# A change to a kernel

A Trainium2 kernel in raw Bass. Each change is traced through the code before it is run; then its result is given, and at the end why.

## The inputs

From the reference program:

~~~python
kernel_name = 'mk_seq_preln_d1_jaxref_r4_96f8ed'
_drawn_inputs = setup_inputs
def setup_inputs(seed: int=0):
    np.random.seed(seed)
    _w = jnp.asarray
    def _L0_attn_setup():
        import jax, jax.numpy as jnp
        import numpy as np
        B, T, D = (2, 512, 256)
        H = 16
        HD = D // H
        WINDOW = 128
        N_GLOBAL = 1
        SCALE = 1.0 / np.sqrt(HD)
        def _attend_mask(T):
            idx = jnp.arange(T)
            dist = jnp.abs(idx[:, None] - idx[None, :])
            attend = dist <= WINDOW
            glb = idx < N_GLOBAL
            attend = attend | glb[:, None] | glb[None, :]
            return attend
        key = jax.random.key(seed)
        ks = jax.random.split(key, 5)
        scale_w = 1.0 / np.sqrt(D)
        return {'x': jax.random.normal(ks[0], (B, T, D), dtype=jnp.float32), 'Wq': jax.random.normal(ks[1], (D, D), dtype=jnp.float32) * scale_w, 'Wk': jax.random.normal(ks[2], (D, D), dtype=jnp.float32) * scale_w, 'Wv': jax.random.normal(ks[3], (D, D), dtype=jnp.float32) * scale_w, 'Wo': jax.random.normal(ks[4], (D, D), dtype=jnp.float32) * scale_w}
    _L0_attn_in = _L0_attn_setup()
    def _L0_ffn_setup():
        import jax, jax.numpy as jnp
        import numpy as np
        def _bitlinear(x, w_latent):
            scale = jax.lax.stop_gradient(jnp.clip(jnp.mean(jnp.abs(w_latent), axis=1, keepdims=True), 1e-05, None))
            tern = jnp.clip(jnp.round(w_latent / scale), -1.0, 1.0)
            w = w_latent + jax.lax.stop_gradient(tern - w_latent)
            return x @ (w * scale).T
        key = jax.random.key(seed)
        ks = jax.random.split(key, 6)
        dim, hidden, rank = (256, 1024, 16)
        B, S = (4, 1024)
        x = jax.random.normal(ks[0], (B, S, dim), dtype=jnp.float32)
        w_fc = 0.02 * jax.random.normal(ks[1], (hidden, dim), dtype=jnp.float32)
        w_proj = 0.02 * jax.random.normal(ks[2], (dim, hidden), dtype=jnp.float32)
        u = 0.02 * jax.random.normal(ks[3], (hidden, rank), dtype=jnp.float32)
        v = 0.02 * jax.random.normal(ks[4], (rank, dim), dtype=jnp.float32)
        fast_b = jax.random.normal(ks[5], (rank, rank), dtype=jnp.float32)
        gate = jnp.float32(0.05)
        return {'x': x, 'fast_b': fast_b, 'w_fc': w_fc, 'w_proj': w_proj, 'u': u, 'v': v, 'gate': gate}
    _L0_ffn_in = _L0_ffn_setup()
    _d = {'L0_attn_x': _L0_attn_in['x'], 'L0_attn_Wq': _L0_attn_in['Wq'], 'L0_attn_Wk': _L0_attn_in['Wk'], 'L0_attn_Wv': _L0_attn_in['Wv'], 'L0_attn_Wo': _L0_attn_in['Wo'], 'L0_ffn_fast_b': _L0_ffn_in['fast_b'], 'L0_ffn_w_fc': _L0_ffn_in['w_fc'], 'L0_ffn_w_proj': _L0_ffn_in['w_proj'], 'L0_ffn_u': _L0_ffn_in['u'], 'L0_ffn_v': _L0_ffn_in['v'], 'L0_ffn_gate': _L0_ffn_in['gate']}
    _x0 = _d['L0_attn_x']
    _d['L0_attn_x'] = jax.random.normal(jax.random.fold_in(jax.random.key(seed), 1), (4, 2048, 256), dtype=_x0.dtype)
    del _x0
    return _d
def setup_inputs(seed=0):
    import zlib
    import numpy as np
    out = dict(_drawn_inputs(seed))
    spreads = {}
    factors = {'L0_ffn_fast_b': 8.0, 'L0_ffn_u': 8.0, 'L0_ffn_v': 8.0}
    for name, (base, spread) in spreads.items():
        noise = np.random.default_rng([zlib.crc32(name.encode()), seed]).standard_normal(out[name].shape)
        drawn = base * np.exp(spread * noise) if base else spread * noise
        out[name] = jnp.asarray(drawn.astype(out[name].dtype))
    for name, factor in factors.items():
        out[name] = (out[name] * factor).astype(out[name].dtype)
    return out
~~~

## The kernel

This version passes the check below. Parts that the changes do not touch are left out, as marked.

~~~python
from contextlib import ExitStack
import numpy as np
import concourse.bass as bass
from concourse import mybir
ACT = mybir.ActivationFunctionType
ALU = mybir.AluOpType
AX = mybir.AxisListType
F32 = mybir.dt.float32
F32R = mybir.dt.float32r
BF16 = mybir.dt.bfloat16
P = 128
B, T, D = 4, 2048, 256
H, HD = 16, 16
# ... lines 14 to 16 left out
N = B * T
KT = D // P
GT = 512
TB = GT // P
G = N // GT
GB = T // GT
VW = HD + 1
VROW = H * VW
EPS = 1e-5
QSCALE = 1.0 / float(np.sqrt(HD))
# ... lines 27 to 34 left out
SLOT_ROWS = SLOTS * HD
SHIFT_ROWS = 3
NQ = 4
UPG = H // NQ
UNITS = G * UPG
# ... lines 40 to 46 left out
class Group:
    def __init__(self, g):
        self.g, self.par, self.half = g, g % 2, g // 2
        self.ring, self.turn = g % 4, g // 4
        self.batch, self.of_batch = g // GB, g % GB
def wait(eng, sem, value):
    if value > 0:
# ... lines 54 to 60 stand in the diff
    pool.affine_select(out=tile, in_=tile, compare_op=ALU.is_equal, fill=0.0, base=0,
                       pattern=[[-1, P]], channel_multiplier=1).then_inc(sem, 1)
class Norm:
    def __init__(self, nc, ctx, name, outer=None, powers=0):
        self.powers = powers
        def sb(n, shape):
            return ctx.enter_context(nc.sbuf_tensor(f"{name}_{n}", shape, F32))
        self.name = name
        self.stats = sb("stats", [P, TB, 6])
        self.mv = sb("meanvar", [P, 2, TB, 2])
        self.ve = sb("var_eps", [P, 2, TB])
        self.sd = sb("stddev", [P, 2, TB])
        self.r0 = sb("rstd_first", [P, TB])
# ... lines 74 to 81 stand in the diff
            ins = v.bn_stats(self.stats[:, t, :], x[:, t, :])
        ins.then_inc(self.s_step, 1)
        v.wait_ge(self.s_step, base + 1)
        for t in range(TB):
            ins = v.bn_aggr(self.mv[:, par, t, :], self.stats[:, t, :])
        ins.then_inc(self.s_step, 1)
        v.wait_ge(self.s_step, base + 2)
        v.tensor_scalar(self.ve[:, par, :], self.mv[:, par, :, 1], EPS, None, ALU.add).then_inc(self.s_step, 1)
    def root(self, a, q):
        a.wait_ge(self.s_step, q.g * 3 + 3)
        a.activation(self.sd[:, q.par, :], self.ve[:, q.par, :], ACT.Sqrt).then_inc(self.s_sd, 1)
    def rstd(self, v, q):
        par, base = q.par, q.g * 5
        v.wait_ge(self.s_sd, q.g + 1 - self.powers)
        v.reciprocal(self.r0[:], self.sd[:, par, :]).then_inc(self.s_back, 1)
        v.wait_ge(self.s_back, base + 1)
        v.tensor_tensor(self.t0[:], self.ve[:, par, :], self.r0[:], ALU.mult).then_inc(self.s_back, 1)
        v.wait_ge(self.s_back, base + 2)
        v.tensor_tensor(self.t0[:], self.t0[:], self.r0[:], ALU.mult).then_inc(self.s_back, 1)
        v.wait_ge(self.s_back, base + 3)
        v.tensor_scalar(self.t0[:], self.t0[:], -0.5, 1.5, ALU.mult, ALU.add).then_inc(self.s_back, 1)
        v.wait_ge(self.s_back, base + 4)
        v.tensor_tensor(self.rs[:, par], self.t0[:], self.r0[:], ALU.mult).then_inc(self.s_back, 1)
    def power(self, pool, q):
        pool.memset(self.exponent[:], -0.5).then_inc(self.s_power, 1)
        pool.wait_ge(self.s_power, 1)
        pool.wait_ge(self.s_step, q.g * 3 + 3)
        pool.tensor_tensor(self.r0[:], self.ve[:, q.par, :], self.exponent[:], ALU.pow).then_inc(self.s_power, 1)
    def rstd_power(self, v, q):
        ve = self.ve[:, q.par, :]
        for step, out in enumerate((self.r0[:], self.rs[:, q.par])):
            v.wait_ge(self.s_power, 4 * step + 2)
            v.tensor_tensor(self.t0[:], ve, self.r0[:], ALU.mult).then_inc(self.s_power, 1)
            v.wait_ge(self.s_power, 4 * step + 3)
            v.tensor_tensor(self.t0[:], self.t0[:], self.r0[:], ALU.mult).then_inc(self.s_power, 1)
            v.wait_ge(self.s_power, 4 * step + 4)
            v.tensor_scalar(self.t0[:], self.t0[:], -0.5, 1.5, ALU.mult, ALU.add).then_inc(self.s_power, 1)
            v.wait_ge(self.s_power, 4 * step + 5)
            ins = v.tensor_tensor(out, self.t0[:], self.r0[:], ALU.mult)
# ... lines 121 to 126 stand in the diff
        for t in blocks:
            ins = v.tensor_scalar(xn[:, t, :], x[:, t, :], self.mv[:, par, t, 0:1], self.rs[:, par, t:t + 1],
                                  ALU.subtract, ALU.mult)
        if TB - 1 in blocks:
            ins.then_inc(self.s_scaled, 1)
# ... lines 132 to 136 left out
        ins = pe.matmul(out, lhs_lo[k], rhs_hi[k], start=False, stop=(k == n - 1))
# ... lines 138 to 148 left out
def stage_project(nc, x, attn_w, q_dram, k_dram, va_dram, o_dram, weights):
    NB, QR, VS = T // P, 32, VROW + VW
    with ExitStack() as ctx:
        def sb(name, shape, dt=F32):
            return ctx.enter_context(nc.sbuf_tensor(f"p_{name}", shape, dt))
        def sem(name):
            return ctx.enter_context(nc.semaphore(f"p_{name}"))
        xb = sb("x", [P, 4, TB, D])
        xn = sb("xn", [P, 2, TB, D])
        xt_hi = sb("xt_hi", [P, 2, KT, GT], F32R)
        ident = sb("ident", [P, P])
        w_in = sb("w_in", [P, 3, KT, D])
        wt_hi = sb("wt_hi", [P, 2, KT, D], F32R)
        wt_lo = sb("wt_lo", [P, 2, KT, D], F32R)
        wv_hi = sb("wv_hi", [P, B, KT, D + H], F32R)
        wv_lo = sb("wv_lo", [P, B, KT, D + H], F32R)
        wq_t = sb("wq_t", [P, KT, D])
        x0, x0n = sb("x0", [B, D]), sb("x0n", [B, D])
        x0_stats, x0_mv = sb("x0_stats", [B, 6]), sb("x0_meanvar", [B, 2])
        x0_ve, x0_sd, x0_r0 = sb("x0_var_eps", [B, 1]), sb("x0_stddev", [B, 1]), sb("x0_rstd_first", [B, 1])
        x0_t0, x0_rs = sb("x0_newton", [B, 1]), sb("x0_rstd", [B, 1])
        x0_t = sb("x0_t", [P, KT, B])
        head_of = sb("head_of", [P, KT, H])
        q0 = sb("q0", [P, KT, B])
        q0_d = sb("q0_diag", [P, KT, B, H])
# ... lines 174 to 179 left out
        own = sb("own", [P, H, VW])
        seq_of = sb("seq_of", [P, B])
        ones = sb("ones", [P, P])
        m_tok, m_neg, m_diag = sb("m_tok", [P, B * H]), sb("m_neg", [B * H, 1]), sb("m_diag", [B * H, B * H])
        w0 = sb("w0", [P, B, NB, H])
        rden = sb("rden", [P, 1])
        picked = sb("picked", [P, H, VW])
# ... lines 187 to 193 stand in the diff
        s_w, s_id, s_ones = sem("weights_in"), sem("ident"), sem("ones")
        s_wt, s_whi, s_wlo = sem("w_turned"), sem("w_hi"), sem("w_lo")
        s_x0, s_x0v, s_x0sd, s_x0pe = sem("x0_in"), sem("x0_vector"), sem("x0_sd"), sem("x0_tensor")
        s_chi, s_clo = sem("c_hi"), sem("c_lo")
        s_x = [sem(f"x_in{i}") for i in range(4)]
        s_t, s_hi, s_lo = sem("turned"), sem("xt_hi"), sem("xt_lo")
# ... lines 200 to 204 left out
        s_mask = sem("mask")
# ... lines 206 to 210 left out
        s0_of = v_of[:, :, :, VROW:VROW + H]
        LN, LT, LP = 1, 2, 3
# ... lines 213 to 219 left out
        block = ctx.enter_context(nc.Block())
        @block.sync
        def _(sp):
            sp.dma_start(x0[:], x[:, 0:1, :].rearrange("b a d -> (b a) d")).then_inc(s_x0, DMA)
            for w in range(3):
                sp.dma_start(w_in[:, w], attn_w[w].rearrange("(m p) k -> p m k", p=P)).then_inc(s_w, DMA)
            def body(at):
                if q := at(0):
                    wait(sp, norm.s_scaled, q.g - 4 + 1)
                    sp.dma_start(xb[:, q.ring], x_v[bass.ds(q.g, 1)].rearrange("a p t d -> (a p) t d")
                                 ).then_inc(s_x[q.ring], DMA)
                    weights.load(sp, q.g)
                if q := at(LP):
                    for m in range(KT):
                        rows = q_dram[bass.ds(q.g, 1), 2 * m:2 * m + 2].rearrange("a i d s h t -> (a i d) s h t")
                        for part, done in ((HIGH, s_high), (MID, s_mid), (LOW, s_low)):
                            sp.wait_ge(done, q.g * 4 + m + 1)
                            sp.dma_start(rows[:, PLACE[0][part]], q_parts[:, q.par, m, PLACE[0][part]]
                                         ).then_inc(s_qout[q.par], DMA)
                    for m in range(KT):
                        rows = k_dram[bass.ds(q.g, 1), 2 * m:2 * m + 2].rearrange("a i d s h t -> (a i d) s h t")
                        sp.wait_ge(s_gap, q.g * KT + m + 1)
                        for place in range(PARTS):
                            sp.dma_start(rows[:, place], k_parts[:, q.par, m, place]).then_inc(s_kout[q.par], DMA)
                    sp.wait_ge(s_vout, q.g * TB + TB)
                    sp.dma_start(va_dram[bass.ds(q.g * GT, GT), :].rearrange("(t p) n -> p t n", p=P),
                                 va[:, bass.ds(q.g * TB, TB), 0:VROW]).then_inc(s_vstored, DMA)
            sweep(body, LP)
            for par in range(2):
                sp.wait_ge(s_qout[par], DMA * STORES * (G // 2))
                sp.wait_ge(s_kout[par], DMA * STORES * (G // 2))
            sp.wait_ge(s_vstored, DMA * G)
# ... lines 252 to 255 left out
        def _(pool):
            identity(pool, ident[:], s_id)
            count = [s_mask, 0]
            for k in range(KT):
                block_mask(pool, head_of[:, k, :], H, HD, k * P, count, QSCALE)
            pool.memset(va[:, :, 0:VROW].rearrange("p n (h e) -> p n h e", e=VW)[:, :, :, HD:VW], 1.0
# ... lines 262 to 265 left out
            pool.wait_ge(s_one, 1)
            pool.memset(own[:], 0.0).then_inc(s_mask, 1)
            pool.wait_ge(s_mask, count[1] + 1)
            for b in range(B):
                pool.affine_select(out=own[:], in_=own[:], compare_op=ALU.not_equal, fill=1.0, base=-QR * b,
# ... lines 271 to 279 stand in the diff
                        pool.tensor_tensor(part_of(q, u, LOW), rest[:, u, :].rearrange("p (n e) -> p n e", e=P),
                                           part_of(q, u, MID), ALU.subtract).then_inc(s_low, 1)
                        if u < KT:
                            continue
                        m = u - KT
                        keys = k_parts[:, q.par, m].rearrange("p s (n e) -> p s n e", e=KPITCH)
                        pool.wait_ge(s_low, q.g * 4 + u + 1)
                        if q.of_batch == 0:
                            wait(pool, s_gap, (q.g - 1) * KT + m + 1)
                            pool.tensor_tensor(key0[:, m, :], keys[:, :, 0, 1], one[:], ALU.mult).then_inc(s_key0, 1)
                            pool.wait_ge(s_key0, q.batch * KT + m + 1)
                        pool.tensor_tensor(keys[:, :, :, 0], key0[:, m, :].unsqueeze(2).broadcast_to([P, PARTS, TB]),
                                           one[:].unsqueeze(2).broadcast_to([P, PARTS, TB]), ALU.mult
                                           ).then_inc(s_gap, 1)
            sweep(body, LP)
        @block.tensor
        def _(pe):
            pe.wait_ge(s_id, 2)
            for w in range(3):
# ... lines 299 to 305 stand in the diff
            for k in range(KT):
                ins = pe.transpose(x0_bank[:, k * B:(k + 1) * B], x0n[:, k * P:k * P + P], ident[0:B, 0:B])
            ins.then_inc(s_x0pe, 1)
            pe.wait_ge(s_x0v, 10)
            pe.wait_ge(s_whi, 1)
            for m in range(KT):
                for k in range(KT):
# ... lines 313 to 326 stand in the diff
                def turn():
                    if q := at(LT):
                        pe.wait_ge(norm.s_scaled, q.g + 1)
                        for k in range(KT):
                            wait(pe, s_lo, (q.g - 1) * KT + k + 1)
                            for t in range(TB):
                                ins = pe.transpose(t_bank[k][:, t * P:t * P + P],
                                                   xn[:, q.par, t, k * P:k * P + P], ident[:])
                            ins.then_inc(s_t, 1)
                q = at(LP)
                if q:
                    pe.wait_ge(s_lo, q.g * KT + KT)
                    xh = [xt_hi[:, q.par, k, :] for k in range(KT)]
                    xl = [xt_lo[:, q.par, k, :] for k in range(KT)]
                for u in range(2 * KT):
                    if u == KT + 1:
# ... lines 343 to 358 stand in the diff
            weights.pe_w1(pe, 0)
            pe.wait_ge(s_rv, 1)
            pe.transpose(turn_bank[0:B * H, 0:P], m_tok[:], ident[:]).then_inc(s_rpe, 1)
            weights.pe_w1(pe, 1)
            pe.wait_ge(s_rv, 3)
            pe.matmul(over_bank[:, 0:B * H], ones[0:B * H, :], m_diag[:], start=True, stop=True).then_inc(s_rpe, 1)
            pe.wait_ge(s_rexp, 1)
            for n in range(NB):
                for b in range(B):
                    ins = pe.matmul(sum_bank[QR * b:QR * b + H, 0:VROW], w0[:, b, n, :], v_of[:, b, n, 0:VROW],
# ... lines 369 to 379 left out
                weights.pe_w2(pe, n)
            weights.pe_mag(pe)
            pe.wait_ge(s_rv, 7)
            pe.matmul(total_bank[0:B, 0:VROW], seq_of[:], picked[:].rearrange("p h e -> p (h e)"),
# ... lines 384 to 408 stand in the diff
                    act.wait_ge(s_rest, q.g * 4 + u + 1)
                    act.activation(part_of(q, u, MID), rest[:, u, :].rearrange("p (n e) -> p n e", e=P), ACT.Copy
                                   ).then_inc(s_mid, 1)
                for u in range(2 * KT):
                    if q:
# ... lines 414 to 416 left out
                        act.activation(part_of(q, u, HIGH), blocks(qk_bank[u]), ACT.Copy,
                                       scale=QSCALE if u < KT else 1.0).then_inc(s_high, 1)
                    if u == KT and (t := at(LT)):
                        wait(act, s_v, (t.g - 2) * TB + TB)
                        for k in range(KT):
                            act.wait_ge(s_t, t.g * KT + k + 1)
                            act.activation(xt_hi[:, t.par, k, :], t_bank[k][:], ACT.Copy).then_inc(s_hi, 1)
                    if q and u:
                        mid(u - 1)
                    if u == 2 and (t := at(LN)):
                        norm.root(act, t)
                if q:
                    if q.g == 0:
                        act.wait_ge(s_ones, 1)
                    for t in range(TB):
                        if t == 2:
                            mid(2 * KT - 1)
                        act.wait_ge(s_v, q.g * TB + t + 1)
                        act.activation(va[:, bass.ds(q.g * TB + t, 1), :].rearrange("p a (h e) -> p (a h) e", e=VW)
# ... lines 436 to 442 stand in the diff
            act.wait_ge(s_rv, 4)
            act.activation(w0[:].rearrange("p b n h -> p (b n h)"), w0[:].rearrange("p b n h -> p (b n h)"), ACT.Exp
                           ).then_inc(s_rexp, 1)
            weights.act_w1(act, 2)
# ... lines 447 to 453 left out
        def _(dve):
            dve.memset(ones[:], 1.0)
            dve.wait_ge(s_x0, DMA)
            dve.bn_stats(x0_stats[:], x0[:]).then_inc(s_x0v, 1)
            dve.wait_ge(s_x0v, 1)
            dve.bn_aggr(x0_mv[:], x0_stats[:]).then_inc(s_x0v, 1)
            dve.wait_ge(s_x0v, 2)
            dve.tensor_scalar(x0_ve[:], x0_mv[:, 1:2], EPS, None, ALU.add).then_inc(s_x0v, 1)
            dve.wait_ge(s_x0sd, 1)
            dve.reciprocal(x0_r0[:], x0_sd[:]).then_inc(s_x0v, 1)
            dve.wait_ge(s_x0v, 4)
            dve.tensor_tensor(x0_t0[:], x0_ve[:], x0_r0[:], ALU.mult).then_inc(s_x0v, 1)
            dve.wait_ge(s_x0v, 5)
            dve.tensor_tensor(x0_t0[:], x0_t0[:], x0_r0[:], ALU.mult).then_inc(s_x0v, 1)
            dve.wait_ge(s_x0v, 6)
            dve.tensor_scalar(x0_t0[:], x0_t0[:], -0.5, 1.5, ALU.mult, ALU.add).then_inc(s_x0v, 1)
            dve.wait_ge(s_x0v, 7)
# ... lines 471 to 501 stand in the diff
                    if q:
                        dve.wait_ge(s_high, q.g * 4 + u + 1)
                        wait(dve, s_low, (q.g - 1) * 4 + u + 1)
                        out = rest[:, u, :].rearrange("p (n e) -> p n e", e=P)
                        if u < KT:
                            ins = dve.scalar_tensor_tensor(out=rest[:, u, :], in0=qk_bank[u][:], scalar=QSCALE,
                                                           in1=q_parts[:, q.par, u, PLACE[0][HIGH], :],
                                                           op0=ALU.mult, op1=ALU.subtract)
                        else:
                            ins = dve.tensor_tensor(out, blocks(qk_bank[u]), part_of(q, u, HIGH), ALU.subtract)
                        ins.then_inc(s_rest, 1)
                    if q and u == 2:
                        weights.dve_part(dve, 2 * q.g)
                    if u == KT and (t := at(LT)):
                        for k in range(KT):
# ... lines 517 to 530 stand in the diff
            dve.wait_ge(s_rpe, 1)
            dve.tensor_reduce(m_neg[:], turn_bank[0:B * H, 0:P], AX.X, ALU.max, negate=True).then_inc(s_rv, 1)
            dve.wait_ge(s_rv, 2)
            dve.tensor_scalar(m_diag[:], ident[0:B * H, 0:B * H], m_neg[:, 0:1], None, ALU.mult).then_inc(s_rv, 1)
            dve.wait_ge(s_rpe, 2)
            for b in range(B):
                ins = dve.tensor_tensor(w0[:, b], s0_of[:, b],
                                        over_bank[:, b * H:(b + 1) * H].unsqueeze(1).broadcast_to([P, NB, H]), ALU.add)
            ins.then_inc(s_rv, 1)
            weights.dve_low(dve)
            for n in range((2 * G - weights.TERN2) // 2, 4 * KT):
                weights.dve_ternary2(dve, n)
            dve.wait_ge(s_rpe, 3)
            dve.wait_ge(s_mask, MASKS)
            dve.reciprocal(rden[:], sum_bank[:, HD:VW]).then_inc(s_rv, 1)
            dve.wait_ge(s_rv, 5)
            dve.scalar_tensor_tensor(out=picked[:].rearrange("p h e -> p (h e)"), in0=sum_bank[:, 0:VROW],
                                     scalar=rden[:, 0:1], in1=own[:].rearrange("p h e -> p (h e)"),
                                     op0=ALU.mult, op1=ALU.mult).then_inc(s_rv, 2)
            dve.wait_ge(s_rpe, 4)
            dve.tensor_copy(row[:], total_bank[0:B, 0:VROW].rearrange("b (h e) -> b h e", h=H)[:, :, 0:HD]
# ... lines 552 to 559 left out
def march(body, lags):
    for i in range(UNITS + lags):
        body(lambda lag, i=i: Unit(i - lag) if 0 <= i - lag < UNITS else None)
SCORE_TILES = ((0, 0, 1, 0, 3), (0, 3, 4, 3, 1),
# ... lines 564 to 570 left out
TILES = NQ * TB
# ... lines 572 to 585 left out
class Weights:
    def __init__(self, nc, outer, wo, fast_b, w_fc, w_proj, u, v, gate):
        def sem(name):
            return outer.enter_context(nc.semaphore(f"w_{name}"))
        with ExitStack() as place:
            def sb(name, shape, dt=F32R):
                return place.enter_context(nc.sbuf_tensor(f"w_{name}", shape, dt))
# ... lines 593 to 602 left out
    def keep(self, nc, ctx):
        ctx.enter_context(nc.sbuf_tensor("w_place", [P, self.words], F32))
    def begin(self, nc, ctx, ident, ones, ring):
        def sb(name, shape, dt=F32):
            return ctx.enter_context(nc.sbuf_tensor(f"z_{name}", shape, dt))
        self.nc, self.ident, self.ones, self.ring = nc, ident, ones, ring
# ... lines 609 to 636 left out
    def dve_part(self, dve, i):
# ... lines 638 to 642 left out
        elif i == self.U:
            dve.wait_ge(self.s_dve, self.DONE1)
            dve.wait_ge(self.s_in, self.SMALL * DMA)
            dve.tensor_tensor(self.u_div[:], self.u_in[:], self.inv1[:].unsqueeze(2).broadcast_to([P, MH, RANK]),
                              ALU.mult).then_inc(self.s_u, 1)
# ... lines 648 to 678 left out
    def dve_scales(self, dve, mag, half, nhalf, width, sums, start):
        dve.wait_ge(self.s_dve, start + sums)
        dve.tensor_scalar(mag[:], mag[:], 1.0 / width, 1e-5, ALU.mult, ALU.max).then_inc(self.s_dve, 1)
        dve.wait_ge(self.s_dve, start + sums + 1)
        dve.tensor_scalar(half[:], mag[:], 0.5, None, ALU.mult)
        dve.tensor_scalar(nhalf[:], mag[:], -0.5, None, ALU.mult).then_inc(self.s_dve, 1)
    DONE1, DONE2 = 7, 7 + KT + 2
    def dve_ternary(self, dve, w, half, nhalf, done, n):
# ... lines 687 to 691 left out
        dve.tensor_tensor(self.below[:], w, nhalf.broadcast_to([P, D]), ALU.is_lt).then_inc(self.s_low, 1)
# ... lines 693 to 695 left out
    def dve_low(self, dve):
# ... lines 697 to 701 left out
        dve.tensor_scalar(self.v_low[:], self.ring[1][:, 0:KT * RANK].rearrange("p (k r) -> p k r", k=KT),
                          self.gate_c[:, 0:1], None, ALU.mult).then_inc(self.s_lo, 1)
# ... lines 704 to 710 left out
        dve.tensor_tensor(self.v_t[:, :, 0, 32:32 + RANK], self.v_low[:],
                          self.v_t[:, :, 0, 0:RANK].bitcast(F32), ALU.subtract).then_inc(self.s_lo, 1)
        dve.wait_ge(self.s_pc, 1)
        dve.tensor_tensor(self.wo_lo[:].rearrange("p k n -> p (k n)"), self.ring[0][:],
                          self.wo_hi[:].bitcast(F32).rearrange("p k n -> p (k n)"), ALU.subtract).then_inc(self.s_lo, 1)
# ... lines 716 to 760 left out
    def act_wo(self, act):
        act.wait_ge(self.s_pt, 1)
        act.activation(self.wo_hi[:].rearrange("p k n -> p (k n)"), self.ring[0][:], ACT.Copy).then_inc(self.s_pc, 1)
    def act_w1(self, act, n):
        k, c = n // 2, n % 2 * GT
        act.wait_ge(self.s_pt, 3 + n)
        act.activation(self.w1_t[:, k, c:c + GT], self.ring[(2 + n) % 4][:], ACT.Copy).then_inc(self.s_pc, 1)
    def act_u(self, act, n):
        act.wait_ge(self.s_pt, 7 + n)
        act.activation(self.u_t[:, n * GT:(n + 1) * GT], self.ring[2 + n][:], ACT.Copy).then_inc(self.s_pc, 1)
# ... lines 771 to 774 left out
    def act_mag(self, act):
        act.wait_ge(self.s_pt, 13)
        act.activation(self.mag_row[:], self.ring[0][:], ACT.Copy).then_inc(self.s_pc, 1)
class Shared:
    def __init__(self, nc, ctx):
        def sb(name, shape, dt=F32):
            return ctx.enter_context(nc.sbuf_tensor(f"e_{name}", shape, dt))
        def sem(name):
            return ctx.enter_context(nc.semaphore(f"e_{name}"))
        self.nc = nc
        with ExitStack() as place:
            def over(name, shape, dt=F32):
                return place.enter_context(nc.sbuf_tensor(f"f_{name}", shape, dt))
# ... lines 788 to 815 left out
        self.banks = [psum[:, i, :] for i in range(8)]
# ... lines 817 to 828 left out
    def act_sums_read(self, act, u):
# ... lines 830 to 832 left out
        act.activation(self.turned[:, u.upar],
                       self.turn[TURN_OF_S % TURN_BANKS][:].rearrange("p (t h e) -> p t h e", t=TB, h=NQ)
                       [:, :, :, 0:VW], ACT.Copy).then_inc(self.s_s_read, 1)
# ... lines 836 to 838 left out
def stage_attend(nc, outer, block, q_dram, k_dram, va_dram, o_dram, sh, feed):
    with ExitStack() as ctx:
        def sb(name, shape, dt=F32):
            return ctx.enter_context(nc.sbuf_tensor(f"a_{name}", shape, dt))
        def sem(name):
            return outer.enter_context(nc.semaphore(f"a_{name}"))
# ... lines 845 to 854 left out
        shift = sb("shift", [TILES, 2, SHIFT_ROWS, P], BF16)
# ... lines 856 to 883 left out
        def _(sp):
            def body(at):
                if u := at(0):
# ... lines 887 to 891 left out
                    for which, src, dst in places:
                        src = src.rearrange("a d s h t -> (a d) s h t")
                        sp.dma_start(dst[0:PARTS * HD], src.rearrange("d s h t -> (d s) h t")).then_inc(landed, DMA)
# ... lines 895 to 897 left out
                if u := at(L_SHIFT):
                    if u.n < Q_BUFS:
                        sp.wait_ge(s_zero, u.n + 1)
                    for part, ready in ((HIGH, s_high), (MID, s_mid), (LOW, s_low)):
                        sp.wait_ge(ready, u.n + 1)
                        row = qw[u.q][SLOT_ROWS + part:SLOT_ROWS + part + 1, :, :]
                        sp.dma_start(row.rearrange("s h (t q) -> s (h t) q", q=P),
                                     shift[:, u.upar, part, :]).then_inc(s_row[u.upar], DMA)
# ... lines 906 to 930 left out
        def _(pool):
# ... lines 932 to 959 left out
            def body(at):
# ... lines 961 to 1008 left out
        def _(pe):
            pe.wait_ge(s_init, 3)
            pe.wait_ge(s_pool, 2)
            def body(at):
# ... lines 1013 to 1069 left out
                def sum_block(o):
# ... lines 1071 to 1078 left out
                    if in_group(up.gi, kb):
                        third, col, _, qb, m = [x for x in SCORE_TILES if x[2] == kb][0]
# ... lines 1081 to 1111 left out
        def _(act):
            def body(at):
                us, um, uo = at(L_SCORE), at(L_SHIFT), at(L_OUT)
                if uo:
                    act.wait_ge(s_sum, uo.n + 1)
                    wait(act, s_s, uo.n - 1)
                    act.activation(sums[:, uo.upar, :], sum_bank[:], ACT.Copy).then_inc(s_sumout, 1)
                if um:
                    act.wait_ge(s_m, um.n + 1)
                    wait(act, s_row[um.upar], um.uhalf * DMA * SHIFT_ROWS)
                    act.activation(shift[:, um.upar, HIGH, :], turn[TURN_OF_M % TURN_BANKS][0:TILES, 0:P], ACT.Copy,
                                   scale=-1.0).then_inc(s_high, 1)
                if uo and uo.n == UNITS - 2:
                    feed.act_o_high(act, Group(1))
                for c in range(CHUNKS):
                    if us:
                        act.wait_ge(s_score, us.n * CHUNKS + c + 1)
                        if c == 0:
                            wait(act, s_sum, us.n - 1)
                        act.activation(pe_w[:, us.upar, c * CHUNK:(c + 1) * CHUNK], score[c % 2][:], ACT.Exp
                                       ).then_inc(s_exp, 1)
                    if uo and c == 0 and uo.n < UNITS - 1:
                        sh.act_sums_read(act, uo)
                    if um and c == 1:
                        act.wait_ge(s_rest, um.n + 1)
                        act.activation(shift[:, um.upar, MID, :], rest[:], ACT.Copy).then_inc(s_mid, 1)
                    if um and c == 4:
                        act.wait_ge(s_d0, um.n + 1)
                        wait(act, s_den, um.n + 1 - P0_BUFS)
                        act.activation(p0[:, um.p0].rearrange("p h t -> p (h t)"), d0[:, um.upar, :], ACT.Exp
                                       ).then_inc(s_p0, 1)
                if uo and uo.n == UNITS - 2:
                    feed.act_norm_high(act, Group(0))
            march(body, L_OUT)
        @block.vector
        def _(dve):
# ... lines 1148 to 1154 left out
            def body(at):
# ... lines 1156 to 1190 left out
class Feed:
    def __init__(self, nc, ctx, x, o_dram, sh, weights, out):
        def sem(name):
            return ctx.enter_context(nc.semaphore(f"f_{name}"))
        self.sh, self.w = sh, weights
        self.scaled = ctx.enter_context(nc.sbuf_tensor("f_scaled", [P, 2, 2 * D], F32))
        self.norm = Norm(nc, ctx, "n2", powers=1)
        banks = sh.banks
# ... lines 1199 to 1388 left out
def stage_feed(block, feed):
    sh, norm = feed.sh, feed.norm
# ... lines 1391 to 1395 left out
    def _(sp):
# ... lines 1397 to 1400 left out
        def body(at):
            if q := at(LB):
                feed.store(sp, q)
            if q := at(-1):
                feed.load_o(sp, q)
                feed.load_x(sp, q)
                if q.g == 4:
                    feed.store_attention(sp)
# ... lines 1409 to 1412 left out
    def _(pool):
# ... lines 1414 to 1417 left out
    def _(pe):
        def body(at):
            qa, qx, qf = at(0), at(LX), at(LF)
            if qf:
                feed.pe_low_rank(pe, qf)
                feed.pe_ternary(pe, qf, 0)
                feed.pe_ternary(pe, qf, 1)
                if qf.g == 0:
                    sh.pe_sums_turned(pe, Unit(UNITS - 1))
                feed.pe_low(pe, qf, 0)
                feed.pe_low(pe, qf, 1)
            if qa:
                feed.pe_turn_o(pe, qa, qf)
            if qf:
                for j in range(2, MH):
                    feed.pe_ternary(pe, qf, j)
                    feed.pe_low(pe, qf, j)
                    if j >= 3:
                        feed.pe_output(pe, qf, j - 3)
            if qx:
                feed.pe_turn_norm(pe, qx)
            if qf:
                feed.pe_output(pe, qf, MH - 3)
            if qa:
                feed.pe_attention(pe, qa)
            if qf:
                feed.pe_output(pe, qf, MH - 2)
                feed.pe_output(pe, qf, MH - 1)
        steps(body)
    @block.scalar
    def _(act):
        def body(at):
            qa, qx, qf = at(0), at(LX), at(LF)
            if qf:
                feed.act_z_high(act, qf)
                if qf.g == 0:
                    sh.act_sums_read(act, Unit(UNITS - 1))
            for j in range(MH):
                if qf:
                    feed.act_squares(act, qf, j)
                if j == 1 and qx:
                    norm.root(act, qx)
                if j == 2 and qa:
                    feed.act_o_high(act, qa)
            if qx:
                feed.act_norm_high(act, qx)
        steps(body)
    @block.vector
    def _(dve):
        def body(at):
            qa, qx, qf, qb = at(0), at(LX), at(LF), at(LB)
            if qb:
                feed.dve_scaled(dve, qb)
            if qf:
                feed.dve_z_low(dve, qf)
            if qb:
                feed.dve_final(dve, qb)
            if qx:
                feed.dve_front(dve, qx)
            if qf and qf.g == 0:
                sh.dve_denominators(dve, Unit(UNITS - 1))
            for j in range(MH):
                if qf:
                    feed.dve_square_low(dve, qf, j)
                if j == 1 and qx:
                    norm.rstd(dve, qx)
                if j == 2 and qa:
                    feed.dve_o_low(dve, qa)
                if j in (3, 4) and qx:
                    feed.dve_scale(dve, qx, range((j - 3) * 2, (j - 3) * 2 + 2))
            if qx:
                feed.dve_norm_low(dve, qx)
            if qa:
                feed.dve_x1(dve, qa)
# ... lines 1492 to 1523 left out
~~~

## The check

Each version is built for the chip and then run in the instruction-level simulator with its race detector on. The run must end, and the outputs must be finite and agree with the reference within bounds. A version can fail by a data race, a semaphore race, a deadlock, NaN or inf, wrong values, a read of memory that it has not written, or a refusal by the build. The simulator fills memory that was never written with NaN and refuses most reads of bytes that still belong to an earlier tile.

## Change 1, to the kernel above

~~~diff
--- before.py
+++ after.py
@@ -54,7 +54,9 @@
         eng.wait_ge(sem, value)
 def sweep(body, lags):
     for i in range(G + lags):
-        body(lambda lag, i=i: Group(i - lag) if 0 <= i - lag < G else None)
+        step(body, i)
+def step(body, i):
+    body(lambda lag: Group(i - lag) if 0 <= i - lag < G else None)
 def identity(pool, tile, sem):
     pool.memset(tile, 1.0).then_inc(sem, 1)
     pool.wait_ge(sem, 1)
@@ -74,8 +76,9 @@
         self.t0 = sb("newton", [P, TB])
         self.rs = sb("rstd", [P, 2, TB])
         self.exponent = sb("exponent", [P, TB])
-        self.s_step, self.s_sd, self.s_back, self.s_scaled, self.s_power = (
-            (outer or ctx).enter_context(nc.semaphore(f"{name}_{n}")) for n in ("step", "sd", "back", "scaled", "power"))
+        self.shift = sb("shift", [P, 2, TB])
+        self.s_step, self.s_sd, self.s_back, self.s_shift, self.s_scaled, self.s_power = (
+            (outer or ctx).enter_context(nc.semaphore(f"{name}_{n}")) for n in ("step", "sd", "back", "shift", "scaled", "power"))
     def front(self, v, x, q):
         par, base = q.par, q.g * 3
         for t in range(TB):
@@ -121,6 +124,16 @@
             if step == 0:
                 ins.then_inc(self.s_power, 1)
         ins.then_inc(self.s_back, 5)
+    def shifts(self, v, q):
+        v.wait_ge(self.s_back, q.g * 5 + 5)
+        v.scalar_tensor_tensor(out=self.shift[:, q.par], in0=self.mv[:, q.par, :, 0], scalar=-1.0,
+                               in1=self.rs[:, q.par], op0=ALU.mult, op1=ALU.mult).then_inc(self.s_shift, 1)
+    def scale_act(self, a, x, xn, q):
+        a.wait_ge(self.s_shift, q.g + 1)
+        for t in range(TB):
+            ins = a.activation(xn[:, t, :], x[:, t, :], ACT.Identity, bias=self.shift[:, q.par, t:t + 1],
+                               scale=self.rs[:, q.par, t:t + 1])
+        ins.then_inc(self.s_scaled, 1)
     def scale(self, v, x, xn, q, blocks):
         par = q.par
         v.wait_ge(self.s_back, q.g * 5 + 5)
@@ -187,7 +200,8 @@
         row = sb("row", [B, H, HD])
         banks = [ctx.enter_context(nc.psum_tensor(f"p_bank{i}", [P, GT], F32)) for i in range(8)]
         t_bank, qk_bank, v_bank = banks[0:2], banks[2:6], banks[6:8]
-        x0_bank, c_bank = banks[3], banks[4]
+        w_bank, x0_bank = (banks[2], banks[4], banks[6]), banks[7]
+        c_bank = x0_bank[:, P:2 * P]
         turn_bank, over_bank, sum_bank, total_bank = banks[0], banks[1], banks[2], banks[3]
         norm = Norm(nc, ctx, "n1")
         weights.begin(nc, ctx, ident, ones, (qk_bank[2], qk_bank[3], v_bank[0], v_bank[1]))
@@ -271,9 +285,6 @@
                                    pattern=[[-1, H], [0, VW]], channel_multiplier=1).then_inc(s_mask, 1)
                 pool.wait_ge(s_mask, count[1] + 2 + b)
             def body(at):
-                if q := at(LT):
-                    wait(pool, s_t, (q.g - 2) * KT + KT)
-                    norm.scale(pool, xb[:, q.ring], xn[:, q.par], q, range(TB))
                 if q := at(LP):
                     for u in range(2 * KT):
                         pool.wait_ge(s_mid, q.g * 4 + u + 1)
@@ -299,7 +310,7 @@
                 pe.wait_ge(s_w, 3 * DMA)
                 for k in range(KT):
                     for m in range(KT):
-                        ins = pe.transpose(banks[w][:, k * D + m * P:k * D + m * P + P],
+                        ins = pe.transpose(w_bank[w][:, k * D + m * P:k * D + m * P + P],
                                            w_in[:, w, m, k * P:k * P + P], ident[:])
                 ins.then_inc(s_wt, 1)
             pe.wait_ge(s_x0v, 9)
@@ -313,14 +324,6 @@
                     ins = pe.matmul(x0_bank[:, (KT + m) * B:(KT + m + 1) * B], wq_t[:, k, m * P:m * P + P],
                                     x0_t[:, k, :], start=(k == 0), stop=(k == KT - 1))
             ins.then_inc(s_x0pe, 1)
-            pe.wait_ge(s_x0v, 12)
-            for k in range(KT):
-                for m in range(KT):
-                    ins = pe.matmul(c_bank[:, k * B * H:(k + 1) * B * H], w_in[:, 1, m, k * P:k * P + P],
-                                    q0_d[:, m].rearrange("p b h -> p (b h)"), start=(m == 0), stop=(m == KT - 1))
-            ins.then_inc(s_x0pe, 1)
-            pe.wait_ge(s_wlo, 3)
-            pe.wait_ge(s_clo, 1)
             def wv(tile, q):
                 return [tile[:, bass.ds(q.batch, 1), k, :].rearrange("p a n -> p (a n)") for k in range(KT)]
             def body(at):
@@ -343,16 +346,30 @@
                         turn()
                     if q:
                         w, m = u // KT, (u % KT) * P
+                        if q.g == 0 and u % KT == 0:
+                            pe.wait_ge(s_wlo, w + 1)
                         wait(pe, s_rest, (q.g - 1) * 4 + u + 1)
                         three_pass(pe, qk_bank[u][:], [wt_hi[:, w, k, m:m + P] for k in range(KT)],
                                    [wt_lo[:, w, k, m:m + P] for k in range(KT)], xh, xl).then_inc(s_qk, 1)
                 if q:
+                    if q.g == 0:
+                        pe.wait_ge(s_wlo, 3)
+                        pe.wait_ge(s_clo, 1)
                     for t in range(TB):
                         wait(pe, s_vout, q.g * TB + t - 1)
                         cut = slice(t * P, (t + 1) * P)
                         three_pass(pe, v_bank[t % 2][:, 0:D + H], [a[:, cut] for a in xh], [a[:, cut] for a in xl],
                                    wv(wv_hi, q), wv(wv_lo, q)).then_inc(s_v, 1)
-            sweep(body, LP)
+            for i in range(LP):
+                step(body, i)
+            pe.wait_ge(s_x0v, 12)
+            for k in range(KT):
+                for m in range(KT):
+                    ins = pe.matmul(c_bank[:, k * B * H:(k + 1) * B * H], w_in[:, 1, m, k * P:k * P + P],
+                                    q0_d[:, m].rearrange("p b h -> p (b h)"), start=(m == 0), stop=(m == KT - 1))
+            ins.then_inc(s_x0pe, 1)
+            for i in range(LP, G + LP):
+                step(body, i)
             pe.wait_ge(s_rest, G * 2 * KT)
             weights.pe_wo(pe)
             pe.wait_ge(s_vout, G * TB)
@@ -384,25 +401,19 @@
                       start=True, stop=True).then_inc(s_rpe, 1)
         @block.scalar
         def _(act):
+            act.wait_ge(s_x0v, 3)
+            act.activation(x0_sd[:], x0_ve[:], ACT.Sqrt).then_inc(s_x0sd, 1)
             act.wait_ge(s_wt, 1)
-            act.activation(wq_t[:].rearrange("p k n -> p (k n)"), banks[0][:], ACT.Copy).then_inc(s_whi, 1)
+            act.activation(wq_t[:].rearrange("p k n -> p (k n)"), w_bank[0][:], ACT.Copy).then_inc(s_whi, 1)
             for w in range(2):
                 act.wait_ge(s_wt, w + 1)
                 for k in range(KT):
                     ins = act.activation(wt_hi[:, w, k].rearrange("p (i d h) -> p i h d", d=HD, h=NQ),
-                                         banks[w][:, k * D:(k + 1) * D].rearrange("p (i h d) -> p i h d", d=HD, h=NQ),
+                                         w_bank[w][:, k * D:(k + 1) * D].rearrange("p (i h d) -> p i h d", d=HD, h=NQ),
                                          ACT.Copy)
                 ins.then_inc(s_whi, 1)
-            act.wait_ge(s_x0v, 3)
-            act.activation(x0_sd[:], x0_ve[:], ACT.Sqrt).then_inc(s_x0sd, 1)
-            act.wait_ge(s_wt, 3)
-            for b in range(B):
-                ins = act.activation(wv_hi[:, b, :, 0:D], banks[2][:].rearrange("p (k n) -> p k n", k=KT), ACT.Copy)
-            ins.then_inc(s_whi, 1)
-            act.wait_ge(s_x0pe, 3)
-            act.activation(wv_hi[:, :, :, D:D + H],
-                           c_bank[:, 0:KT * B * H].rearrange("p (k b h) -> p b k h", k=KT, b=B), ACT.Copy
-                           ).then_inc(s_chi, 1)
+            def wv_part(b):
+                return act.activation(wv_hi[:, b, :, 0:D], w_bank[2][:].rearrange("p (k n) -> p k n", k=KT), ACT.Copy)
             def body(at):
                 q = at(LP)
                 def mid(u):
@@ -436,7 +447,24 @@
                                        [:, :, 0:HD],
                                        v_bank[t % 2][:, 0:D + H].rearrange("p (h e) -> p h e", e=HD),
                                        ACT.Copy).then_inc(s_vout, 1)
-            sweep(body, LP)
+                if t := at(LN):
+                    wait(act, s_t, (t.g - 2) * KT + KT)
+                    norm.scale_act(act, xb[:, t.ring], xn[:, t.par], t)
+            for i in range(LT):
+                step(body, i)
+            act.wait_ge(s_wt, 3)
+            for b in range(B // 2):
+                wv_part(b)
+            step(body, LT)
+            for b in range(B // 2, B):
+                ins = wv_part(b)
+            ins.then_inc(s_whi, 1)
+            act.wait_ge(s_x0pe, 3)
+            act.activation(wv_hi[:, :, :, D:D + H],
+                           c_bank[:, 0:KT * B * H].rearrange("p (k b h) -> p b k h", k=KT, b=B), ACT.Copy
+                           ).then_inc(s_chi, 1)
+            for i in range(LP, G + LP):
+                step(body, i)
             weights.act_wo(act)
             weights.act_w1(act, 0)
             weights.act_w1(act, 1)
@@ -471,31 +499,14 @@
             dve.tensor_tensor(x0_rs[:], x0_t0[:], x0_r0[:], ALU.mult).then_inc(s_x0v, 1)
             dve.wait_ge(s_x0v, 8)
             dve.tensor_scalar(x0n[:], x0[:], x0_mv[:, 0:1], x0_rs[:], ALU.subtract, ALU.mult).then_inc(s_x0v, 1)
-            for w in range(2):
+            def w_low(w):
                 dve.wait_ge(s_whi, w + 2)
                 for k in range(KT):
                     ins = dve.tensor_tensor(
                         wt_lo[:, w, k].rearrange("p (i d h) -> p i h d", d=HD, h=NQ),
-                        banks[w][:, k * D:(k + 1) * D].rearrange("p (i h d) -> p i h d", d=HD, h=NQ),
+                        w_bank[w][:, k * D:(k + 1) * D].rearrange("p (i h d) -> p i h d", d=HD, h=NQ),
                         wt_hi[:, w, k].bitcast(F32).rearrange("p (i d h) -> p i h d", d=HD, h=NQ), ALU.subtract)
                 ins.then_inc(s_wlo, 1)
-            dve.wait_ge(s_x0pe, 1)
-            dve.tensor_copy(x0_t[:].rearrange("p k b -> p (k b)"), x0_bank[:, 0:KT * B]).then_inc(s_x0v, 1)
-            dve.wait_ge(s_x0pe, 2)
-            dve.tensor_copy(q0[:].rearrange("p k b -> p (k b)"), x0_bank[:, KT * B:2 * KT * B]).then_inc(s_x0v, 1)
-            dve.wait_ge(s_x0v, 11)
-            dve.wait_ge(s_mask, 3 * KT)
-            dve.tensor_tensor(q0_d[:], head_of[:].unsqueeze(2).broadcast_to([P, KT, B, H]),
-                              q0[:].unsqueeze(3).broadcast_to([P, KT, B, H]), ALU.mult).then_inc(s_x0v, 1)
-            dve.wait_ge(s_whi, 4)
-            for b in range(B):
-                ins = dve.tensor_tensor(wv_lo[:, b, :, 0:D], banks[2][:].rearrange("p (k n) -> p k n", k=KT),
-                                        wv_hi[:, b, :, 0:D].bitcast(F32), ALU.subtract)
-            ins.then_inc(s_wlo, 1)
-            dve.wait_ge(s_chi, 1)
-            dve.tensor_tensor(wv_lo[:, :, :, D:D + H],
-                              c_bank[:, 0:KT * B * H].rearrange("p (k b h) -> p b k h", k=KT, b=B),
-                              wv_hi[:, :, :, D:D + H].bitcast(F32), ALU.subtract).then_inc(s_clo, 1)
             def body(at):
                 q = at(LP)
                 for u in range(2 * KT):
@@ -517,14 +528,38 @@
                             dve.wait_ge(s_hi, t.g * KT + k + 1)
                             dve.tensor_tensor(xt_lo[:, t.par, k, :], t_bank[k][:],
                                               xt_hi[:, t.par, k, :].bitcast(F32), ALU.subtract).then_inc(s_lo, 1)
-                    if u == 1 and (t := at(LN)):
+                    if (t := at(LN)) and u == (3 if t.g == 1 else 1):
                         dve.wait_ge(s_x[t.ring], (t.turn + 1) * DMA)
                         norm.front(dve, xb[:, t.ring], t)
                 if q := at(LN):
                     norm.rstd(dve, q)
+                    norm.shifts(dve, q)
                 if q := at(LP):
                     weights.dve_part(dve, 2 * q.g + 1)
-            sweep(body, LP)
+            for i in range(LT):
+                step(body, i)
+            dve.wait_ge(s_x0pe, 1)
+            dve.tensor_copy(x0_t[:].rearrange("p k b -> p (k b)"), x0_bank[:, 0:KT * B]).then_inc(s_x0v, 1)
+            w_low(0)
+            dve.wait_ge(s_x0pe, 2)
+            dve.tensor_copy(q0[:].rearrange("p k b -> p (k b)"), x0_bank[:, KT * B:2 * KT * B]).then_inc(s_x0v, 1)
+            dve.wait_ge(s_x0v, 11)
+            dve.wait_ge(s_mask, 3 * KT)
+            dve.tensor_tensor(q0_d[:], head_of[:].unsqueeze(2).broadcast_to([P, KT, B, H]),
+                              q0[:].unsqueeze(3).broadcast_to([P, KT, B, H]), ALU.mult).then_inc(s_x0v, 1)
+            step(body, LT)
+            w_low(1)
+            dve.wait_ge(s_whi, 4)
+            for b in range(B):
+                ins = dve.tensor_tensor(wv_lo[:, b, :, 0:D], w_bank[2][:].rearrange("p (k n) -> p k n", k=KT),
+                                        wv_hi[:, b, :, 0:D].bitcast(F32), ALU.subtract)
+            ins.then_inc(s_wlo, 1)
+            dve.wait_ge(s_chi, 1)
+            dve.tensor_tensor(wv_lo[:, :, :, D:D + H],
+                              c_bank[:, 0:KT * B * H].rearrange("p (k b h) -> p b k h", k=KT, b=B),
+                              wv_hi[:, :, :, D:D + H].bitcast(F32), ALU.subtract).then_inc(s_clo, 1)
+            for i in range(LP, G + LP):
+                step(body, i)
             dve.wait_ge(s_vout, G * TB)
             dve.tensor_reduce(m_tok[:].rearrange("p (b h) -> p b h", b=B), s0_of.rearrange("p b n h -> p b h n"),
                               AX.X, ALU.max).then_inc(s_rv, 1)
~~~

### Trace

1. Hunks in order.
 - `sweep` now calls a new `step(body, i)`.
 - `Norm` gains `shift` [P,2,TB] and semaphore `s_shift`, plus methods `shifts` (vector) and `scale_act` (scalar).
 - The prologue banks become `w_bank` = banks 2, 4, 6 and `x0_bank` = bank 7. `c_bank` becomes columns 128:256 of bank 7.
 - Pool loses `norm.scale` and its `s_t` wait.
 - PE transposes into `w_bank`, and the c matmuls move between steps LP-1 and LP. The waits on `s_wlo` and `s_clo` move into the body for g=0.
 - ACT does `x0_sd` first, splits the wv copies around step LT, and runs `scale_act` at LN.
 - DVE splits its prologue around steps 0-1, 2 and 3 onward, and delays front(1) to u=3.

2. `step` binds `i` as a parameter, so the lambda sees the right index. The loops 0..1, 2, 3..18 (DVE, ACT) and 0..2, 3..18 (PE) each cover 0..18 once. The semaphore tuple and its name tuple both read step, sd, back, shift, scaled, power. Growth is 32 bytes per partition per Norm and one semaphore each, which is small.

3. Operands of the new instructions. `shifts` computes (mean * -1) * rstd on [P,4] SBUF operands, with mean at inner step 2, which is legal. `scale_act` computes Identity(rs*x + shift) with [P,1] fp32 pointers. The Trainium skill's "ScalarE: Activation LUTs" gives func(scale*in + bias) with both allowed as per-partition pointers. The value (x-mean)*rstd is unchanged apart from rounding.

4. Does `c_bank` fit? It uses KT*B*H = 128 columns, 128..255 of bank 7. The x0 transposes use columns 0..7 and q0 uses 8..15. The groups run one after another, so no `start` clears an open group. PE writes q0 after `s_x0v` 10 (x0_t copied) and c after `s_x0v` 12, which follows the q0 copy at 11. ACT reads c after `s_x0pe` 3 and DVE after `s_chi` 1. No two engines share bank 7 unordered.

5. Could ACT and DVE collide on a w bank? ACT reads bank 2 (wq_t, `s_whi` 1; wt_hi, 2), then bank 4 (3), then bank 6 (4). DVE `w_low(0)` waits 2, `w_low(1)` waits 3, and the wv pass waits 4. Each DVE read starts after ACT has left that bank.

6. Main loop overwriting the prologue banks, g=0, step 3. At u=0, bank 2 is written after `s_wlo` 1, which follows both ACT reads and the DVE read. At u=1, bank 3 has no prologue user. At u=2, `w` is 1 and the wait is `s_wlo` 2, which covers bank 4. At u=3, bank 5 is free. V writes bank 6 at t=0 and bank 7 at t=1, after `s_wlo` 3 and `s_clo` 1. Those same waits supply wt_hi/wt_lo and wv_hi/wv_lo before their first read. The early turn of group 0 writes banks 0 and 1, which the prologue no longer touches.

7. Startup as a chain.
 - DVE reaches `s_x0v` 3, ACT gives `s_x0sd` 1, and DVE continues to 9. PE turns the weights and x0, giving `s_x0pe` 1. ACT issues whi 1..3.
 - DVE step 1: front(0) gives `s_step` 3. ACT root(0) gives `s_sd` 1, DVE rstd gives `s_back` 5, then `s_shift` 1. ACT `scale_act` gives `s_scaled` 1.
 - DVE then copies x0_t (10) and runs w_low(0). PE, needing 10 and whi 1, issues q0 and reaches `s_x0pe` 2. DVE reaches 11 and 12 once Pool's masks are done, which Pool does before its body.
 - PE step 2 turns group 0 after `s_scaled` 1, giving `s_t` 2. It then issues c, giving `s_x0pe` 3. Nothing waits backwards.

8. Could step 2 deadlock between ACT and DVE? ACT at u=2 first copies xt_hi (`s_hi` 1, 2), then root(1) waits `s_step` 6. DVE at u=2 waits `s_hi` 1 and 2, writes xt_lo, and at u=3 runs front(1), giving `s_step` 6. ACT root(1) gives `s_sd` 2, DVE gives `s_shift` 2, and ACT scales group 1 (`s_scaled` 2). ACT then finishes wv (`s_whi` 4) and reads c. DVE proceeds w_low(1), wlo 3, clo 1. All of this is reachable.

9. Step 3 and onward. PE turn(1) at u=3 needs `s_scaled` 2 and `s_lo` 1, 2, both met. ACT xt_hi(1) needs `s_t` 3, 4, and PE reaches these without `s_rest` because q.g-1 is negative. Front(2) is back at u=1, before ACT's root(2) at u=2. ACT finishes the va copies and only then waits `s_shift` 3. DVE's `rstd` and `shifts` do not need the va copies, and PE's V has been drained by them.
 For a middle group g=8 at step 9, ACT waits `s_t` (8-2)*2+2 = 14, from turn(6) at step 8. For the last, g=15 at step 16, the wait is 28. Steps 17 and 18 have no LN group.

10. Buffer reuse.
 - xn[par]: ACT writes g only after all transposes of g-2, by that `s_t` wait. PE reads after `s_scaled` g+1.
 - xb[ring]: SP loads g after `s_scaled` g-3. That increment follows `s_shift`, hence DVE's front, hence `s_x`. Thus ACT's read of xb is also ordered after the DMA although it waits on no `s_x` itself.
 - rs and shift [par]: could DVE rewrite them for g+2 while ACT still scales g? DVE rstd(g+2) waits `s_sd` g+3 from root(g+2). Between these, ACT waited for `s_t` of turn(g), which PE issued after `s_scaled` g+1. The read is therefore complete through a semaphore chain.
 - sd[par]: root(g+2) follows ACT's wait on `s_shift` g+1, after DVE read sd.
 - mv is read by `shifts` after bn_aggr, whose step increment DVE waited on; rs is read after `s_back` 5g+5.

11. What went with Pool's removed block? Its `s_t` wait guarded xn, now guarded on ACT. Pool's remaining work waits `s_mid` and `s_low`, and the keys path waits `s_gap` and `s_key0`; none read xn. `s_scaled` has ACT as its only incrementer in this stage, one per group, so its waits stay unambiguous. Full waits on k_parts reuse by ACT lie partly in omitted lines and are not altered.

12. SP holds no new cycle: load(4) at step 4 follows the stores of group 0 and `s_scaled` 1, while DVE first wants it at step 5. The deferred c matmuls read `w_in` and `q0_d`, which no printed line rewrites in this stage.

13. Every place followed closes. The riskiest access is the first main-loop matmuls writing banks 2, 4, 6 and 7 over prologue data. It closes with `pe.wait_ge(s_wlo, w + 1)`, `pe.wait_ge(s_wlo, 3)` and `pe.wait_ge(s_clo, 1)`. The next is xn written by ACT, closed by `wait(act, s_t, (t.g - 2) * KT + KT)`. The forecast is a pass, with a small remainder for omitted lines such as space and semaphore totals.

Verdict before the run: it passes the check (chance of passing: 90 in 100).

### Result

The version passed the check. It also gave the right result on a Trainium2 chip.

## Why change 1 passed

A near version failed with a data race:

~~~text
PsumBankConflict: PSUM bank conflict (core 0): DVE READ(p_bank3) and the earlier PE WRITE(p_bank3) both use PSUM bank 3, partitions 0-31, and nothing orders them: the earlier instruction is PE instruction #37 and engine DVE is only synchronized with PE instructions through #26.
Prior Instruction I-756 :  PE Matmult out=[dt.float32@p_bank3_set:[[512, 128], [1, 512]]] in=[dt.float32r@p_xt_hi_set:[[2048, 128], [1, 512]], dt.float32r@p_wt_hi_set+128:[[1024, 128], [1, 128]]] start_tensor_calc=True stop_tensor_calc=False tile_size=(128, 128) tile_position=(0, 0) 
[cut]
~~~

From that version to this one:

~~~diff
--- before.py
+++ after.py
@@ -201,5 +201,5 @@
         banks = [ctx.enter_context(nc.psum_tensor(f"p_bank{i}", [P, GT], F32)) for i in range(8)]
         t_bank, qk_bank, v_bank = banks[0:2], banks[2:6], banks[6:8]
-        w_bank, x0_bank = (banks[2], banks[3], banks[6]), banks[7]
+        w_bank, x0_bank = (banks[2], banks[4], banks[6]), banks[7]
         c_bank = x0_bank[:, P:2 * P]
         turn_bank, over_bank, sum_bank, total_bank = banks[0], banks[1], banks[2], banks[3]
~~~

The easiest place to break is group 0's first main-loop matmuls, which write banks that still hold turned weights. `w_bank` is banks 2, 4 and 6, while `qk_bank` is `banks[2:6]`. At u=0 PE waits `s_wlo` 1 and writes bank 2. At u=1 it waits for no further count and writes bank 3. At u=2, `pe.wait_ge(s_wlo, w + 1)` waits for 2 and bank 4 is written. `w_low(1)` raises that count to 2 after reading `w_bank[1]`, so with bank 4 the write follows the read. Bank 3 has no printed prologue user.

The near version had `banks[3]` as `w_bank[1]`. Its message names a PE write to `p_bank3` with `wt_hi` at offset 128, which is w=0, k=0, m=128, hence u=1. Of the `s_wlo` counts, only 1 was waited for before it. The DVE read of `p_bank3` is likely the one in `w_low(1)`; its instruction is cut. The message states the deciding rule: accesses by two engines to one bank and the same partitions must be ordered. The Trainium skill's "PSUM — Partial Sum Buffer" gives the same rule per bank and quadrant. Bank 6 is held by `s_wlo` 3, and bank 7 by `s_clo` 1.

The trace in hindsight. The forecast was right. Step 6 decided it: it pairs each first-group write with its wait and finds that bank 3, written at u=1 with no new wait, "has no prologue user". That is exactly what the near version lacked. The recounts agree: `c_bank` columns 128 to 255, `s_t` waits of 14 for group 8 and 28 for group 15, `s_step` 6 for group 1, and 32 bytes for `shift`. The run settles the doubts about startup deadlock in steps 7 and 8, and about omitted space and semaphore totals in step 13. Step 11 left `k_parts` reuse partly to omitted lines. Step 13 names the `s_wlo` and `s_clo` waits, but not the bank choice that makes the missing wait at u=1 harmless.

To carry over. When prologue PSUM data is kept alive into a pipelined loop, list the loop's first write to each bank and check that the wait before that very write covers the last prologue reader. Where one wait serves two matmuls, the second one's bank needs the same check.
